# A change to a kernel

A Trainium2 kernel in raw Bass. Each change is traced through the code before it is run; then its result is given, and at the end why.

## The inputs

From the reference program:

~~~python
kernel_name = 'mk_macaron_d1_jaxref_r8_b293f8'
~~~

The reference program's inputs, by name, type and shape:

~~~text
L0_attn_x: float32 [2, 2048, 128]
L0_attn_rope_cos: float32 [508, 4]
L0_attn_rope_sin: float32 [508, 4]
L0_attn_wq: float32 [128, 128]
L0_attn_wk: float32 [128, 128]
L0_attn_wv: float32 [128, 128]
L0_attn_wo: float32 [128, 128]
L0_attn_q_norm_w: float32 [8]
L0_attn_k_norm_w: float32 [8]
L0_ffn_gate_w: float32 [8, 128]
L0_ffn_w_gate: float32 [8, 128, 176]
L0_ffn_w_up: float32 [8, 128, 176]
L0_ffn_w_down: float32 [8, 176, 128]
L0_ffn_sw_gate: float32 [128, 176]
L0_ffn_sw_up: float32 [128, 176]
L0_ffn_sw_down: float32 [176, 128]
L0_ffn_shared_gate_w: float32 [1, 128]
~~~

## The kernel

This version passes the check below. Parts that the changes do not touch are left out, as marked.

~~~python
from contextlib import ExitStack
import concourse.bass as bass
from concourse import mybir
F32 = mybir.dt.float32
F32R = mybir.dt.float32r
BF16 = mybir.dt.bfloat16
ALU = mybir.AluOpType
ACT = mybir.ActivationFunctionType
AX = mybir.AxisListType
P = 128
D = 128
BATCH, SEQ = 2, 2048
T = BATCH * SEQ
NT = T // P
BLK = 512
NB = T // BLK
TPB = BLK // P
BPS = SEQ // BLK
# ... lines 19 to 21 left out
CH = -(-R // P)
HEADS, HD = 16, 8
HD1 = HD + 1
BH = BATCH * HEADS
PATCH = 508
KT = SEQ // P
LN_EPS, RMS_EPS = 1e-5, 1e-6
BUFS = 3
# ... lines 30 to 33 left out
MR = 3
# ... lines 35 to 40 left out
def build(nc, x_in, rope_cos, rope_sin, wq, wk, wv, wo, q_norm_w, k_norm_w, gate_w, w_gate, w_up,
# ... lines 42 to 50 left out
    with ExitStack() as ctx:
# ... lines 52 to 55 left out
        ps = ctx.enter_context(nc.psum_tensor("ps", [P, 8, BLK], F32))
# ... lines 57 to 65 left out
        block_rows = sb("block_rows", [P, NB, P])
# ... lines 67 to 82 left out
        with ExitStack() as weights_ctx:
            raw_w = [weights_ctx.enter_context(nc.sbuf_tensor("raw_" + w, [P, CH * P], F32))
                     for w in ("wgate", "wup", "wdown")]
            load_phase(nc, sem, sb, locals())
            norm_phase(nc, sem, "n1", ps, x, stats, xnT, ident, gateT, logits,
                       split=list(zip(raw_w, (wgate, wup, wdown))))
# ... lines 89 to 92 left out
        qkv_phase(nc, sem, ps, xnT, (wqT, wkT, wvT), norm_w, head_mean, block_rows, swap, rope,
# ... lines 94 to 96 left out
        output_phase(nc, sem, ps, x, stats, woT, block_rows, o_rows, den_rows)
# ... lines 98 to 101 left out
def load_phase(nc, sem, sb, g):
    ps, ident, raw_w = g["ps"], g["ident"], g["raw_w"]
# ... lines 104 to 109 left out
    turned = sem("ld_turned")
    copied = sem("ld_copied")
    lows = sem("ld_lows")
    with ExitStack() as tmp:
# ... lines 114 to 126 left out
        def _(sp):
# ... lines 128 to 138 left out
            for i, t in enumerate(("rope_cos", "rope_sin")):
                head = P - first_turned
                sp.dma_start(raw_rope[first_turned:P, i, 0, :], g[t][0:head, :]).then_inc(consts, 16)
                sp.dma_start(raw_rope[:, i, 1:TPB, :],
# ... lines 143 to 146 left out
        def _(pool):
# ... lines 148 to 159 left out
            pool.dma_start(g["block_rows"][:], g["c_block_rows"]).then_inc(loaded, 16)
# ... lines 161 to 164 left out
        def _(act):
# ... lines 166 to 170 left out
            for i, w in enumerate(("wgate", "wup", "wdown")):
                act.wait_ge(w_loaded[i], 16 * (2 if i < 2 else 3))
                hi = g[w][HI][:] if i < 2 else g[w][HI][:].rearrange("p c d -> p (c d)")
                act.activation(hi, raw_w[i][:], ACT.Copy).then_inc(rounded, 1)
        @block.tensor
        def _(pe):
            pe.wait_ge(consts, 16 * 16)
            for i in range(4):
                pe.transpose(ps[:, i, 0:D], raw[:, i, :], ident[:]).then_inc(turned, 1)
            pe.transpose(ps[:, 4, 0:E + 1], raw_gate[:], ident[0:E + 1, 0:E + 1]).then_inc(turned, 1)
            pe.matmul(ps[:, 5, 0:2], dim_rows[:], raw_nw[:], start=True, stop=True).then_inc(turned, 1)
            for i in range(2):
                for n in range(TPB):
                    last = pe.transpose(ps[0:HD // 2, 6 + i, n * P:(n + 1) * P], raw_rope[:, i, n, :], ident[:])
                last.then_inc(turned, 1)
            pe.wait_ge(lows, 4)
            for i in range(2):
                pe.wait_ge(copied, 7 + i)
                pe.matmul(ps[:, i, :], pair_rows[:, i, :], ropeT[:, i, :], start=True, stop=True).then_inc(turned, 1)
        @block.vector
        def _(dve):
# ... lines 192 to 204 left out
            dve.wait_ge(turned, 6)
            small = [(g[w], ps[:, i, 0:D]) for i, w in enumerate(("wqT", "wkT", "wvT"))]
            small.append((g["gateT"], ps[:, 4, 0:E + 1]))
            for parts, made in small:
                dve.tensor_copy(parts[HI][:, 0:made.shape[-1]], made).then_inc(copied, 1)
            dve.tensor_copy(g["woT"][:], ps[:, 3, 0:D]).then_inc(copied, 1)
            dve.tensor_scalar(g["norm_w"][:, 0:1], ps[:, 5, 0:1], float(HD) ** -0.5, None, ALU.mult).then_inc(copied, 1)
            for i in range(2):
                dve.wait_ge(turned, 7 + i)
                dve.tensor_copy(ropeT[:, i, :], ps[0:HD // 2, 6 + i, :]).then_inc(copied, 1)
            dve.wait_ge(copied, 4)
            for parts, made in small:
                n = made.shape[-1]
                dve.tensor_tensor(parts[LO][:, 0:n], made, parts[HI][:, 0:n].bitcast(F32), ALU.subtract).then_inc(lows, 1)
# ... lines 219 to 221 left out
            for i in range(2):
                dve.wait_ge(turned, 9 + i)
# ... lines 224 to 228 left out
def norm_phase(nc, sem, tag, ps, x, stats, xnT, ident, gateT=None, logits=None,
               split=()):
    step = sem(tag + "_step")
    rooted = sem(tag + "_rooted")
    normed = sem(tag + "_normed")
    turned = sem(tag + "_turned")
# ... lines 235 to 240 left out
    TURNED, SCORED, BACK, BANKS = 0, 3, 5, 3
    NE = E + 1
    with ExitStack() as tmp:
# ... lines 244 to 248 left out
        mean = tb("mean", [P, NT])
        between = tb("between", [P, NT])
        spread = tb("spread", [P, NT])
        var = tb("var", [P, NT])
        std = tb("std", [P, NT])
        rstd = tb("rstd", [P, NT])
        xn = tb("xn", [P, 2, TPB, D])
# ... lines 256 to 258 left out
        def _(dve):
            even, odd = stats[:, :, 0:3], stats[:, :, 3:6]
            dve.tensor_tensor(total[:], even[:, :, 1], odd[:, :, 1], ALU.add).then_inc(step, 1)
            dve.tensor_tensor(diff[:], even[:, :, 1], odd[:, :, 1], ALU.subtract).then_inc(step, 1)
            dve.tensor_tensor(within[:], even[:, :, 2], odd[:, :, 2], ALU.add).then_inc(step, 1)
            dve.wait_ge(step, 3)
            dve.scalar_tensor_tensor(between[:], diff[:], 0.25, diff[:], ALU.mult, ALU.mult).then_inc(step, 1)
            dve.tensor_scalar(spread[:], within[:], 1.0 / D, LN_EPS, ALU.mult, ALU.add).then_inc(step, 1)
            dve.tensor_scalar(mean[:], total[:], 0.5, None, ALU.mult).then_inc(step, 1)
            dve.wait_ge(step, 6)
            dve.tensor_tensor(var[:], between[:], spread[:], ALU.add).then_inc(step, 1)
            dve.wait_ge(rooted, 1)
            dve.reciprocal(rstd[:], std[:]).then_inc(step, 1)
            dve.wait_ge(step, 8)
            def low(b):
                dve.wait_ge(rounded, b + 1)
                cols = slice(b * BLK, (b + 1) * BLK)
                dve.tensor_tensor(xnT[LO][:, cols], ps[:, TURNED + b % BANKS, :], xnT[HI][:, cols].bitcast(F32),
                                  ALU.subtract).then_inc(rest, 1)
            for b in range(NB):
                if b >= 2:
                    dve.wait_ge(turned, b - 1)
                for j in range(TPB):
                    n = b * TPB + j
                    last = dve.tensor_scalar(xn[:, b % 2, j, :], x[:, n, :], mean[:, n:n + 1], rstd[:, n:n + 1],
                                             ALU.subtract, ALU.mult)
                last.then_inc(normed, 1)
                if b >= 1:
                    low(b - 1)
            low(NB - 1)
        @block.tensor
        def _(pe):
# ... lines 291 to 298 left out
            def turn_back(b):
# ... lines 300 to 302 left out
                for j in range(TPB):
                    last = pe.transpose(ps[:, BACK + b % 2, j * NE:(j + 1) * NE], scoresT[:, b % 2, j * P:(j + 1) * P],
                                        ident[0:NE, 0:NE])
                last.then_inc(back, 1)
            for b in range(NB + 4):
                if b < NB:
                    pe.wait_ge(normed, b + 1)
                    if b >= BANKS:
                        pe.wait_ge(rest, b - BANKS + 1)
                    for j in range(TPB):
                        last = pe.transpose(ps[:, TURNED + b % BANKS, j * P:(j + 1) * P], xn[:, b % 2, j, :], ident[:])
                    last.then_inc(turned, 1)
                if gateT is not None and 2 <= b < NB + 2:
# ... lines 316 to 319 left out
        def _(act):
            act.wait_ge(step, 7)
            act.activation(std[:], var[:], ACT.Sqrt).then_inc(rooted, 1)
            for b in range(NB + 4):
                if b < NB:
                    act.wait_ge(turned, b + 1)
                    act.activation(xnT[HI][:, b * BLK:(b + 1) * BLK], ps[:, TURNED + b % BANKS, :], ACT.Copy).then_inc(rounded, 1)
                if gateT is not None and 2 <= b < NB + 2:
# ... lines 328 to 331 left out
                    act.activation(scoresT[:, n % 2, :], ps[0:NE, SCORED + n % 2, :], ACT.Copy).then_inc(scored_kept, 1)
                if gateT is not None and b >= 4:
                    n = b - 4
                    act.wait_ge(back, n + 1)
                    act.activation(logits[:, n * TPB:(n + 1) * TPB, :],
                                   ps[:, BACK + n % 2, 0:TPB * NE].rearrange("p (n e) -> p n e", e=NE),
                                   ACT.Copy).then_inc(kept, 1)
        if split:
            @block.gpsimd
            def _(pool):
                for raw, parts in split:
                    hi, lo = (a[:] if len(a.shape) == 2 else a[:].rearrange("p c d -> p (c d)") for a in parts)
                    pool.tensor_tensor(lo, raw[:], hi.bitcast(F32), ALU.subtract)
def routing_phase(nc, sem, tag, ps, logits, rank, identb, combT):
    step = sem(tag + "_step")
    shifted = sem(tag + "_shifted")
    exped = sem(tag + "_exped")
    split = sem(tag + "_split")
    turned = sem(tag + "_turned")
    kept = sem(tag + "_kept")
    NE = E + 1
    with ExitStack() as tmp:
# ... lines 354 to 365 left out
        parts = tb("parts", [P, NT, 3, NE], BF16)
# ... lines 367 to 370 left out
        def _(dve):
            count = [0]
            def then(ins):
                count[0] += 1
                ins.then_inc(step, 1)
                dve.wait_ge(step, count[0])
            lg = logits[:, :, 0:E]
            then(dve.tensor_reduce(top[:, 0, :], lg, AX.X, ALU.max))
            dve.tensor_tensor(ex[:], lg, wide(top[:, 0, :]), ALU.subtract).then_inc(shifted, 1)
            dve.wait_ge(exped, 2)
            then(dve.tensor_reduce(top[:, 1, :], ex[:], AX.X, ALU.add))
            then(dve.reciprocal(top[:, 2, :], top[:, 1, :]))
            then(dve.tensor_tensor(prob[:], ex[:], wide(top[:, 2, :]), ALU.mult))
            then(dve.tensor_reduce(top[:, 0, :], prob[:], AX.X, ALU.max))
            then(dve.tensor_tensor(key[:], prob[:], wide(top[:, 0, :]), ALU.is_equal))
            then(dve.tensor_tensor(key[:], key[:], rank[:].unsqueeze(1).broadcast_to([P, NT, E]), ALU.mult))
            then(dve.tensor_reduce(top[:, 3, :], key[:], AX.X, ALU.max))
            then(dve.tensor_tensor(first[:], key[:], wide(top[:, 3, :]), ALU.is_equal))
            then(dve.scalar_tensor_tensor(rest[:], first[:], -2.0, prob[:], ALU.mult, ALU.add))
            then(dve.tensor_reduce(top[:, 1, :], rest[:], AX.X, ALU.max))
            then(dve.tensor_tensor(key[:], rest[:], wide(top[:, 1, :]), ALU.is_equal))
            then(dve.tensor_tensor(key[:], key[:], rank[:].unsqueeze(1).broadcast_to([P, NT, E]), ALU.mult))
            then(dve.tensor_reduce(top[:, 3, :], key[:], AX.X, ALU.max))
# ... lines 394 to 401 left out
            then(dve.tensor_copy(parts[:, :, 0, :], comb[:]))
            then(dve.tensor_tensor(resid[:], comb[:], parts[:, :, 0, :], ALU.subtract))
            then(dve.tensor_copy(parts[:, :, 1, :], resid[:]))
            dve.tensor_tensor(parts[:, :, 2, :], resid[:], parts[:, :, 1, :], ALU.subtract).then_inc(split, 1)
        @block.scalar
        def _(act):
# ... lines 408 to 410 left out
            for b in range(NB):
                act.wait_ge(turned, b + 1)
                act.activation(combT[:, b * BLK:(b + 1) * BLK],
                               ps[0:3 * NE, b % 2, :].bitcast(BF16)[:, 0:BLK], ACT.Copy).then_inc(kept, 1)
        @block.tensor
        def _(pe):
            pe.wait_ge(split, 1)
            for b in range(NB):
                if b >= 2:
                    pe.wait_ge(kept, b - 1)
                for j in range(TPB):
                    last = pe.transpose(ps[0:3 * NE, b % 2, :].bitcast(BF16)[:, j * P:(j + 1) * P],
                                        parts[:, b * TPB + j, :, :].rearrange("p a e -> p (a e)"), identb[:])
                last.then_inc(turned, 1)
def expert_phase(nc, sem, tag, ps, x, xnT, wgate, wup, wdown, expert_rows, combT, ident, stats=None,
# ... lines 426 to 428 left out
    spread = sem(tag + "_spread")
# ... lines 430 to 436 left out
    turned = sem(tag + "_turned")
    added = sem(tag + "_added")
    stored = sem(tag + "_stored")
# ... lines 440 to 444 left out
    with ExitStack() as tmp:
# ... lines 446 to 454 left out
        def over_blocks(eng, first, turn):
            first()
            with eng.Fori(0, NB // 2 - 1) as it:
                for par in range(2):
                    turn(it * 2 + par, par, False)
            turn(NB - 2, 0, False)
            turn(NB - 1, 1, True)
        @block.tensor
        def _(pe):
            def up(blk, par, c):
                n, i, cols = blk * CH + c, (par + c) % 2, slice(c * P, (c + 1) * P)
# ... lines 466 to 468 left out
                for bank, w, done in ((GATE, wgate, gated), (UP, wup, upped)):
# ... lines 470 to 472 left out
                    last.then_inc(done, 1)
                pe.matmul(ps[:, SPREAD + i, :], expert_rows[:, cols], combT[:, tokens],
                          start=True, stop=True).then_inc(spread, 1)
            def down(blk, par, c):
# ... lines 477 to 479 left out
                at = slot[par * CH + c]
                for m, (wp, hp) in enumerate(PASSES):
                    last = pe.matmul(ps[:, Y, :], wdown[wp][0:rows[c], c, :], hidden[hp][0:rows[c], at, :],
# ... lines 483 to 489 left out
            def turn(blk, par, last):
                for c in range(3, CH + 3):
                    if c < CH:
                        up(blk, par, c)
                    elif not last:
                        up(blk + 1, 1 - par, c - CH)
                    if c - 2 < CH:
                        down(blk, par, c - 2)
                    elif not last:
                        down(blk + 1, 1 - par, c - 2 - CH)
                pe.wait_ge(summed_kept, blk + 1 + PRIME)
                pe.wait_ge(added, blk + PRIME)
                for j in range(TPB):
                    tr = pe.transpose(ps[:, YT, j * P:(j + 1) * P], yT[:, j * P:(j + 1) * P], ident[:])
                tr.then_inc(turned, 1)
            over_blocks(pe, first, turn)
        @block.scalar
        def _(act):
            def gate(blk, par, c):
                i = (par + c) % 2
                act.wait_ge(gated, blk * CH + c + 1)
                act.activation(silu[:, i, :], ps[:, GATE + i, :], ACT.Silu).then_inc(silued, 1)
            def round_hidden(blk, par, c):
                act.wait_ge(weighted, blk * CH + c + 1)
                act.activation(hidden[HI][:, slot[par * CH + c], :], full[:, (par + c) % 2, :], ACT.Copy).then_inc(rounded, 1)
# ... lines 515 to 518 left out
            def turn(blk, par, last):
                for c in range(1, CH + 1):
                    if c + 1 < CH:
                        gate(blk, par, c + 1)
                    elif not last:
                        gate(blk + 1, 1 - par, c + 1 - CH)
                    if c < CH:
                        round_hidden(blk, par, c)
                    elif not last:
                        round_hidden(blk + 1, 1 - par, 0)
                act.wait_ge(summed, blk + 1)
                act.activation(yT[:], ps[:, Y, :], ACT.Copy).then_inc(summed_kept, 1)
            prime(act, summed_kept)
            over_blocks(act, first, turn)
        @block.vector
        def _(dve):
            def weigh(blk, par, c):
                n, i = blk * CH + c, (par + c) % 2
# ... lines 537 to 540 left out
                dve.wait_ge(spread, n + 1)
# ... lines 542 to 547 left out
            def turn(blk, par, last):
                for c in range(3, CH + 3):
                    if c < CH:
                        weigh(blk, par, c)
                    elif not last:
                        weigh(blk + 1, 1 - par, c - CH)
                dve.wait_ge(turned, blk + 1)
                tiles = x[:, bass.ds(blk * TPB, TPB), :].rearrange("p n d -> p (n d)")
                dve.scalar_tensor_tensor(tiles, ps[:, YT, :], 0.5, tiles, ALU.mult, ALU.add).then_inc(added, 1)
                if stats is not None:
                    dve.wait_ge(added, blk + 1 + PRIME)
                    for j in range(TPB):
                        dve.bn_stats(stats[:, bass.ds(blk * TPB + j, 1), :].rearrange("p n s -> p (n s)"),
                                     x[:, bass.ds(blk * TPB + j, 1), :].rearrange("p n d -> p (n d)"))
            prime(dve, added)
            over_blocks(dve, first, turn)
        @block.gpsimd
        def _(pool):
            with pool.Fori(0, NB // 2) as it:
                for n2 in range(2 * CH):
                    pool.wait_ge(rounded, it * 2 * CH + n2 + 1)
                    pool.tensor_tensor(hidden[LO][:, slot[n2], :], full[:, n2 % 2, :],
                                       hidden[HI][:, slot[n2], :].bitcast(F32), ALU.subtract).then_inc(hidden_ready, 1)
        if out_dram is not None:
            @block.sync
            def _(sp):
                with sp.Fori(0, NB) as blk:
                    sp.wait_ge(added, blk + 1 + PRIME)
                    sp.dma_start(out_dram[:, bass.ds(blk * TPB, TPB), :],
                                 x[:, bass.ds(blk * TPB, TPB), :]).then_inc(stored, 16)
                sp.wait_ge(stored, 16 * NB)
def qkv_phase(nc, sem, ps, xnT, weights, norm_w, head_mean, block_rows, swap, rope, ident, v, q_rows,
              k_rows):
    projected = sem("qk_projected")
    v_projected = sem("qk_v_projected")
    v_kept = sem("qk_v_kept")
    squared = sem("qk_squared")
    meaned = sem("qk_meaned")
    eps_set = sem("qk_eps_set")
    rooted = sem("qk_rooted")
    inverted = sem("qk_inverted")
    turned = sem("qk_turned")
    turned_kept = sem("qk_turned_kept")
    spread = sem("qk_spread")
    spread_kept = sem("qk_spread_kept")
    normed = sem("qk_normed")
    swapped = sem("qk_swapped")
    cosed = sem("qk_cosed")
    sined = sem("qk_sined")
    roped = sem("qk_roped")
    part0 = sem("qk_part0")
    rest1 = sem("qk_rest1")
    part1 = sem("qk_part1")
    part2 = sem("qk_part2")
    stored = [sem(f"qk_stored{i}") for i in range(2)]
# ... lines 603 to 609 stand in the diff
        def tb(name, shape, dt=F32):
            return tmp.enter_context(nc.sbuf_tensor("qk_" + name, shape, dt))
        eps = tb("eps", [P, 1])
        sq = tb("sq", [P, 2, 2, BLK])
        root = tb("root", [P, FACTORS])
        inv = tb("inv", [P, FACTORS])
        invT = tb("invT", [FACTORS, P])
        rstd = tb("rstd", [P, 2, 2, BLK])
        qn = tb("qn", [P, 2, 2, BLK])
        left = tb("left", [P, 2, 2, BLK])
        parts = tb("parts", [P, 2, 2, 3, BLK], BF16)
        block = tmp.enter_context(nc.Block())
        @block.tensor
        def _(pe):
            def project(m):
                cols = ORDER[m] * BLK
                for i in range(2):
                    if m >= 2:
                        pe.wait_ge(normed, 2 * (m - 2) + i + 1)
                    for n, (wp, xp) in enumerate(PASSES):
                        last = pe.matmul(ps[:, QK + 2 * (m % 2) + i, :], weights[i][wp][:], xnT[xp][:, cols:cols + BLK],
                                         start=(n == 0), stop=(n == len(PASSES) - 1))
                    last.then_inc(projected, 1)
            def project_v(m):
                if m >= 1:
                    pe.wait_ge(v_kept, m)
                for j in range(TPB):
                    tokens = slice(ORDER[m] * BLK + j * P, ORDER[m] * BLK + (j + 1) * P)
                    for n, (xp, wp) in enumerate(PASSES):
                        last = pe.matmul(ps[:, V, j * D:(j + 1) * D], xnT[xp][:, tokens], weights[2][wp][:],
                                         start=(n == 0), stop=(n == len(PASSES) - 1))
                last.then_inc(v_projected, 1)
            def mean(m):
                if m >= 1:
                    pe.wait_ge(rooted, m)
                for i in range(2):
                    pe.wait_ge(squared, 2 * m + i + 1)
                    for j in range(TPB):
                        at = (i * TPB + j) * HEADS
                        last = pe.matmul(ps[:, MEAN, at:at + HEADS], sq[:, m % 2, i, j * P:(j + 1) * P], head_mean[:],
                                         start=True, stop=True)
# ... lines 651 to 660 stand in the diff
                pe.wait_ge(inverted, m + 1)
                pe.transpose(ps[:, MEAN, FACTORS:2 * FACTORS], inv[:], ident[:]).then_inc(turned, 1)
# ... lines 663 to 737 stand in the diff
                                             rstd[:, par, i, :], ALU.mult, ALU.mult).then_inc(normed, 1)
                if m < len(turned_blocks):
                    for i in range(2):
                        dve.wait_ge(normed, 2 * m + i + 1)
                        dve.tensor_tensor(left[:, par, i, :], qn[:, par, i, :], rope[:, 0, :], ALU.mult).then_inc(cosed, 1)
                    for i in range(2):
                        dve.wait_ge(swapped, 2 * m + i + 1)
                        dve.tensor_tensor(rstd[:, par, i, :], ps[:, SWAP, :], rope[:, 1, :], ALU.mult).then_inc(sined, 1)
                    for i in range(2):
                        dve.wait_ge(cosed, 2 * m + i + 1)
# ... lines 748 to 762 stand in the diff
                for i in range(2):
                    pool.wait_ge(part1, 2 * m + i + 1)
                    pool.tensor_tensor(parts[:, m % 2, i, 2, :], left[:, m % 2, i, :], parts[:, m % 2, i, 1, :],
                                       ALU.subtract).then_inc(part2, 1)
        @block.sync
        def _(sp):
            for m in range(NB):
                b, n = divmod(ORDER[m], BPS)
                for i, rows in enumerate((q_rows, k_rows)):
                    sp.wait_ge(part2, 2 * m + i + 1)
                    heads = rows[b * HEADS:(b + 1) * HEADS, :, :, n * BLK:(n + 1) * BLK]
                    sp.dma_start(heads.rearrange("h d j t -> (h d) j t"), parts[:, m % 2, i, :, :]).then_inc(stored[m % 2], 16)
            for i in range(2):
                sp.wait_ge(stored[i], 16 * NB)
def attention_phase(nc, sem, ps, v, identb, q, k, vals, q_rows, k_rows, o_rows, den_rows):
    CHUNKS = SEQ // BLK
    STEPS = KT * CHUNKS
    AHEAD, LAG = 2, 11
    TURNS = BH - AHEAD
    assert TURNS % BUFS == 0 and STEPS % BUFS == 1
    qk_loaded = [sem(f"at_qk_loaded{i}") for i in range(BUFS)]
    max_scored = sem("at_max_scored")
    max_reduced = sem("at_max_reduced")
    max_step = sem("at_max_step")
# ... lines 787 to 795 left out
    SUM_DMAS, LOAD_DMAS = 2 * CHUNKS, 6
    assert PAIRS == [(a, b) for a in range(3) for b in range(3 - a)]
    VSTEPS = 5
    with ExitStack() as tmp:
        def tb(name, shape, dt=F32):
            return tmp.enter_context(nc.sbuf_tensor("at_" + name, shape, dt))
        prob = tb("prob", [P, PROBS, CHUNKS, BLK])
        mx = tb("mx", [P, KT, CHUNKS])
        neg = tb("neg", [P, KT])
        res = tb("res", [P, KT])
        mparts = tb("mparts", [P, MR, KT], BF16)
# ... lines 807 to 809 left out
        S, M, O, X = 0, 3, 6, 7
        @block.gpsimd
        def _(pool):
# ... lines 813 to 820 left out
            with pool.Fori(0, BH // BUFS - 1) as it:
                for i in range(BUFS):
                    replace(it * BUFS + i, i)
            for h in range((BH // BUFS - 1) * BUFS, BH - BUFS):
                replace(h, h % BUFS)
        @block.sync
        def _(sp):
# ... lines 828 to 838 left out
            def store_sums(h):
                sp.wait_ge(sums_kept, h + 1 + PRIME)
                for c in range(CHUNKS):
# ... lines 842 to 844 left out
            def turn(h, i):
                place_maxima(h + 1, (i + 1) % BUFS)
                sp.wait_ge(weighed, (h + 1) * KT + PRIME)
                load(h + BUFS, i)
                store_sums(h)
# ... lines 850 to 853 left out
            with sp.Fori(0, BH // BUFS - 1) as it:
                for i in range(BUFS):
                    turn(it * BUFS + i, i)
            for h in range((BH // BUFS - 1) * BUFS, BH):
                if h < BH - BUFS:
                    turn(h, h % BUFS)
                else:
                    if h < BH - 1:
                        place_maxima(h + 1, (h + 1) % BUFS)
                    store_sums(h)
            sp.wait_ge(sums_stored, 16 * SUM_DMAS * BH + PRIME)
        @block.scalar
        def _(act):
            def exps(h, i, g):
                for c in range(CHUNKS):
                    n = h * STEPS + g * CHUNKS + c
                    act.wait_ge(scored, n + 1)
                    act.activation(prob[:, g % PROBS, c, :], ps[:, S + (i + g * CHUNKS + c) % BUFS, :],
                                   ACT.Exp).then_inc(exped, 1)
            def keep_sums(h):
                act.wait_ge(weighed, (h + 1) * KT + PRIME)
                act.wait_ge(sums_stored, 16 * SUM_DMAS * h + PRIME)
                act.activation(sums[:], ps[:, O, :], ACT.Copy).then_inc(sums_kept, 1)
            def keep_maxima(h):
                act.wait_ge(max_turned, h + 1 + PRIME)
                if not (isinstance(h, int) and h == 0):
                    act.wait_ge(max_placed, 16 * h)
                act.activation(mrows[:], ps[0:MR * KT, X, 0:P], ACT.Copy).then_inc(max_kept, 1)
            def turn(h, i, last=False):
                for g in range(1, KT):
# ... lines 884 to 890 stand in the diff
                    exps(h + 1, i + 1, 0)
                keep_sums(h)
            prime(act, sums_kept)
            keep_maxima(0)
            exps(0, 0, 0)
            with act.Fori(0, TURNS // BUFS) as it:
                for i in range(BUFS):
                    turn(it * BUFS + i, i)
            turn(BH - 2, (BH - 2) % BUFS)
            turn(BH - 1, (BH - 1) % BUFS, last=True)
        @block.tensor
        def _(pe):
            def maxima(h, i, j):
                n, c = h * STEPS + j, j % CHUNKS
                if not (isinstance(n, int) and n < BUFS):
                    pe.wait_ge(max_reduced, n - BUFS + 1)
                pe.matmul(ps[:, M + (i + j) % BUFS, :], q[i][0:MROW, (j // CHUNKS) * P:(j // CHUNKS + 1) * P],
                          k[i][0:MROW, c * BLK:(c + 1) * BLK], start=True, stop=True).then_inc(max_scored, 1)
            def turn_maxima(h):
                pe.wait_ge(max_step, (h + 1) * VSTEPS)
                pe.matmul(ps[0:MR * KT, X, 0:P], mparts[:].rearrange("p a t -> p (a t)"), identb[:],
                          start=True, stop=True).then_inc(max_turned, 1)
            def scores(h, i, g, c):
                n = h * STEPS + g * CHUNKS + c
                if not (isinstance(n, int) and n < BUFS):
                    pe.wait_ge(exped, n - BUFS + 1)
                pe.matmul(ps[:, S + (i + g * CHUNKS + c) % BUFS, :], k[i][:, g * P:(g + 1) * P],
                          q[i][:, c * BLK:(c + 1) * BLK], start=True, stop=True).then_inc(scored, 1)
            def weigh(h, i, g):
                pe.wait_ge(exped, h * STEPS + (g + 1) * CHUNKS)
                if g == 0:
                    pe.wait_ge(values_placed, h + 1)
                    pe.wait_ge(sums_kept, h + PRIME)
                for c in range(CHUNKS):
                    last = pe.matmul(ps[32 * c:32 * c + 32, O, :], vals[i][:, g, :], prob[:, g % PROBS, c, :],
                                     start=(g == 0), stop=(g == KT - 1), skip_group_check=True)
                last.then_inc(weighed, 1)
            def turn(h, i, loads=None, last=False):
                nxt, far = (i + 1) % BUFS, (i + AHEAD) % BUFS
                for g in range(1, KT + 1):
                    if g == LAG + 1 and loads is not None:
                        pe.wait_ge(qk_loaded[far], 16 * LOAD_DMAS * loads)
                    if g == KT and not last:
                        pe.wait_ge(max_placed, 16 * (h + 2))
                    for c in range(CHUNKS):
                        if g < KT:
                            scores(h, i, g, c)
                        elif not last:
                            scores(h + 1, nxt, 0, c)
                        if g <= LAG and not last:
                            maxima(h + 1, nxt, (KT - LAG + g - 1) * CHUNKS + c)
# ... lines 942 to 956 stand in the diff
            with pe.Fori(0, TURNS // BUFS) as it:
                for i in range(BUFS):
                    turn(it * BUFS + i, i, loads=it + 1 + (i + AHEAD) // BUFS)
            turn(BH - 2, (BH - 2) % BUFS)
# ... lines 961 to 988 stand in the diff
    inverted = sem("op_inverted")
    spread = sem("op_spread")
    divided = sem("op_divided")
    projected = sem("op_projected")
    added = sem("op_added")
    SPREAD, OUT = 0, 2
    assert BH * BPS == P
    with ExitStack() as tmp:
        def tb(name, shape):
            return tmp.enter_context(nc.sbuf_tensor("op_" + name, shape, F32))
        o = tb("o", [P, NB, BLK])
        den = tb("den", [P, BLK])
        inv = tb("inv", [P, BLK])
        oT = tb("oT", [P, 2, BLK])
        block = tmp.enter_context(nc.Block())
        def load(eng, blk):
            b, n = divmod(blk, BPS)
            eng.dma_start(o[:, blk, :], o_rows[b * HEADS:(b + 1) * HEADS, :, n * BLK:(n + 1) * BLK]).then_inc(loaded[blk % 2], 16)
        @block.sync
        def _(sp):
            sp.dma_start(den[:], den_rows.rearrange("h a (n t) -> (h a n) t", n=BPS)).then_inc(den_loaded, 16)
            for blk in range(0, NB, 2):
                load(sp, blk)
                sp.wait_ge(loaded[0], 16 * (blk // 2 + 1))
        @block.scalar
        def _(act):
            for blk in range(1, NB, 2):
# ... lines 1016 to 1018 left out
        def _(dve):
            dve.wait_ge(den_loaded, 16)
            dve.reciprocal(inv[:], den[:]).then_inc(inverted, 1)
            for blk in range(NB + 1):
                if blk < NB:
                    dve.wait_ge(loaded[blk % 2], 16 * (blk // 2 + 1))
                    dve.wait_ge(spread, blk + 1)
                    if blk >= 2:
                        dve.wait_ge(projected, blk - 1)
                    dve.tensor_tensor(oT[:, blk % 2, :], o[:, blk, :], ps[:, SPREAD + blk % 2, :], ALU.mult).then_inc(divided, 1)
                if blk >= 1:
                    n = blk - 1
                    dve.wait_ge(projected, n + 1)
                    tiles = x[:, n * TPB:(n + 1) * TPB, :].rearrange("p n d -> p (n d)")
                    dve.tensor_tensor(tiles, ps[:, OUT + n % 2, :], tiles, ALU.add).then_inc(added, 1)
                    dve.wait_ge(added, n + 1)
                    for j in range(n * TPB, (n + 1) * TPB):
                        dve.bn_stats(stats[:, j, :], x[:, j, :])
        @block.tensor
        def _(pe):
            pe.wait_ge(inverted, 1)
            for blk in range(NB + 1):
                if blk < NB:
                    if blk >= 2:
                        pe.wait_ge(divided, blk - 1)
                    pe.matmul(ps[:, SPREAD + blk % 2, :], block_rows[:, blk, :], inv[:], start=True, stop=True).then_inc(spread, 1)
                if blk >= 1:
# ... lines 1046 to 1049 left out
                    for j in range(TPB):
                        last = pe.matmul(ps[:, OUT + n % 2, j * D:(j + 1) * D], oT[:, n % 2, j * P:(j + 1) * P], woT[:],
                                         start=True, stop=True)
                    last.then_inc(projected, 1)
# ... lines 1054 to 1057 left out
def _constants():
# ... lines 1059 to 1062 left out
    return {
        "ident": np.eye(P, dtype=np.float32),
        "expert_rows": (expert[:, None] == col[None, :] // I).astype(np.float32),
        "block_rows": np.stack([row[:, None] == (b * HEADS + row[None, :] // HD) * BPS + n
                                for b in range(BATCH) for n in range(BPS)], axis=1).astype(np.float32),
# ... lines 1068 to 1072 left out
        "head_mean": (row[:, None] // HD == np.arange(HEADS)[None, :]).astype(np.float32) / HD,
# ... lines 1074 to 1094 left out
~~~

## The check

Each version is built for the chip and then run in the instruction-level simulator with its race detector on. The run must end, and the outputs must be finite and agree with the reference within bounds. A version can fail by a data race, a semaphore race, a deadlock, NaN or inf, wrong values, a read of memory that it has not written, or a refusal by the build. The simulator fills memory that was never written with NaN and refuses most reads of bytes that still belong to an earlier tile.

## Change 1, to the kernel above

~~~diff
--- before.py
+++ after.py
@@ -603,7 +603,9 @@
     turned_blocks = [b * BPS + BPS - 1 for b in range(BATCH)]
     ORDER = turned_blocks + [n for n in range(NB) if n not in turned_blocks]
     assert len(turned_blocks) <= 2
-    QK, V, SWAP, MEAN, BACK = 0, 4, 5, 6, 7
+    QK, V, MEAN = 0, 4, 6
+    BACK = (7, 5)
+    SWAP = BACK[1]
     FACTORS = 2 * HEADS * TPB
     assert FACTORS == P and (BATCH, BPS) == (2, TPB)
     with ExitStack() as tmp:
@@ -651,10 +653,12 @@
                 last.then_inc(meaned, 1)
             def spread_back(m, i):
                 pe.wait_ge(turned_kept, m + 1)
-                if m or i:
-                    pe.wait_ge(spread_kept, 2 * m + i)
+                if m >= 1:
+                    pe.wait_ge(spread_kept, 2 * (m - 1) + i + 1)
+                    if m - 1 < len(turned_blocks) and BACK[i] == SWAP:
+                        pe.wait_ge(sined, 2 * m)
                 for j in range(TPB):
-                    last = pe.matmul(ps[:, BACK, j * P:(j + 1) * P], block_rows[:, i * TPB + j, :], invT[:],
+                    last = pe.matmul(ps[:, BACK[i], j * P:(j + 1) * P], block_rows[:, i * TPB + j, :], invT[:],
                                      start=True, stop=True)
                 last.then_inc(spread, 1)
             def turn_factors(m):
@@ -663,75 +667,83 @@
             def exchange(m):
                 for i in range(2):
                     pe.wait_ge(normed, 2 * m + i + 1)
-                    if m or i:
-                        pe.wait_ge(sined, 2 * m + i)
+                    pe.wait_ge(spread_kept, 2 * m + 2)
+                    if i:
+                        pe.wait_ge(sined, 2 * m + 1)
                     pe.matmul(ps[:, SWAP, :], swap[:], qn[:, m % 2, i, :], start=True, stop=True).then_inc(swapped, 1)
-            for m in range(NB + 1):
-                if m < NB:
-                    project(m)
-                if m >= 1:
-                    turn_factors(m - 1)
-                if m < NB:
-                    project_v(m)
-                if m >= 1:
-                    spread_back(m - 1, 0)
-                if m < NB:
-                    mean(m)
-                if m >= 1:
-                    spread_back(m - 1, 1)
-                if 1 <= m < 1 + len(turned_blocks):
-                    exchange(m - 1)
+            project(0)
+            project_v(0)
+            for m in range(NB):
+                mean(m)
+                if m < NB - 1:
+                    project(m + 1)
+                turn_factors(m)
+                spread_back(m, 0)
+                spread_back(m, 1)
+                if m < NB - 1:
+                    project_v(m + 1)
+                if m < len(turned_blocks):
+                    exchange(m)
         @block.scalar
         def _(act):
-            def keep_spread(m, i):
-                act.wait_ge(spread, 2 * m + i + 1)
-                act.activation(rstd[:, m % 2, i, :], ps[:, BACK, :], ACT.Copy).then_inc(spread_kept, 1)
+            def square(m, i):
+                act.wait_ge(projected, 2 * m + i + 1)
+                act.activation(sq[:, m % 2, i, :], ps[:, QK + 2 * (m % 2) + i, :], ACT.Square).then_inc(squared, 1)
+            def keep_v(m):
+                act.wait_ge(v_projected, m + 1)
+                b, n = divmod(ORDER[m], BPS)
+                act.activation(v[:, b, :, n * TPB:(n + 1) * TPB, :].rearrange("p h t d -> p t h d"),
+                               ps[:, V, :].rearrange("p (t h d) -> p t h d", t=TPB, h=HEADS),
+                               ACT.Copy).then_inc(v_kept, 1)
             act.wait_ge(eps_set, 1)
-            for m in range(NB + 1):
-                if m < NB:
-                    for i in range(2):
-                        act.wait_ge(projected, 2 * m + i + 1)
-                        act.activation(sq[:, m % 2, i, :], ps[:, QK + 2 * (m % 2) + i, :], ACT.Square).then_inc(squared, 1)
+            square(0, 0)
+            square(0, 1)
+            keep_v(0)
+            for m in range(NB):
+                act.wait_ge(meaned, m + 1)
                 if m >= 1:
-                    act.wait_ge(turned, m)
+                    act.wait_ge(inverted, m)
+                act.activation(root[:].rearrange("p (i h j) -> p i h j", i=2, h=HEADS),
+                               ps[:, MEAN, 0:FACTORS].rearrange("p (i j h) -> p i h j", i=2, j=TPB),
+                               ACT.Sqrt, bias=eps[:]).then_inc(rooted, 1)
+                if m < NB - 1:
+                    square(m + 1, 0)
+                act.wait_ge(turned, m + 1)
+                if m >= 1:
+                    act.wait_ge(spread, 2 * m)
+                act.activation(invT[:], ps[:, MEAN, FACTORS:2 * FACTORS], ACT.Copy).then_inc(turned_kept, 1)
+                if m < NB - 1:
+                    square(m + 1, 1)
+                for i in range(2):
+                    act.wait_ge(spread, 2 * m + i + 1)
+                    act.activation(rstd[:, m % 2, i, :], ps[:, BACK[i], :], ACT.Copy).then_inc(spread_kept, 1)
+                if m < NB - 1:
+                    keep_v(m + 1)
+                for i in range(2):
+                    act.wait_ge(roped if m < len(turned_blocks) else normed, 2 * m + i + 1)
                     if m >= 2:
-                        act.wait_ge(spread, 2 * (m - 1))
-                    act.activation(invT[:], ps[:, MEAN, FACTORS:2 * FACTORS], ACT.Copy).then_inc(turned_kept, 1)
-                if m < NB:
-                    act.wait_ge(v_projected, m + 1)
-                    b, n = divmod(ORDER[m], BPS)
-                    act.activation(v[:, b, :, n * TPB:(n + 1) * TPB, :].rearrange("p h t d -> p t h d"),
-                                   ps[:, V, :].rearrange("p (t h d) -> p t h d", t=TPB, h=HEADS),
-                                   ACT.Copy).then_inc(v_kept, 1)
-                if m >= 1:
-                    keep_spread(m - 1, 0)
-                if m < NB:
-                    act.wait_ge(meaned, m + 1)
-                    if m >= 1:
-                        act.wait_ge(inverted, m)
-                    act.activation(root[:].rearrange("p (i h j) -> p i h j", i=2, h=HEADS),
-                                   ps[:, MEAN, 0:FACTORS].rearrange("p (i j h) -> p i h j", i=2, j=TPB),
-                                   ACT.Sqrt, bias=eps[:]).then_inc(rooted, 1)
-                if m >= 1:
-                    keep_spread(m - 1, 1)
-                if m >= 1:
-                    for i in range(2):
-                        done = roped if m - 1 < len(turned_blocks) else normed
-                        act.wait_ge(done, 2 * (m - 1) + i + 1)
-                        if m >= 3:
-                            act.wait_ge(stored[(m - 1) % 2], 16 * 2 * ((m - 1) // 2))
-                        act.activation(parts[:, (m - 1) % 2, i, 0, :], qn[:, (m - 1) % 2, i, :], ACT.Copy).then_inc(part0, 1)
+                        act.wait_ge(stored[m % 2], 16 * 2 * (m // 2))
+                    act.activation(parts[:, m % 2, i, 0, :], qn[:, m % 2, i, :], ACT.Copy).then_inc(part0, 1)
         @block.vector
         def _(dve):
-            def invert(m):
+            def split(m):
+                par = m % 2
+                for i in range(2):
+                    dve.wait_ge(part0, 2 * m + i + 1)
+                    dve.tensor_tensor(left[:, par, i, :], qn[:, par, i, :], parts[:, par, i, 0, :],
+                                      ALU.subtract).then_inc(rest1, 1)
+                for i in range(2):
+                    dve.wait_ge(rest1, 2 * m + i + 1)
+                    dve.tensor_copy(parts[:, par, i, 1, :], left[:, par, i, :]).then_inc(part1, 1)
+            dve.memset(eps[:], RMS_EPS).then_inc(eps_set, 1)
+            for m in range(NB):
+                par = m % 2
                 dve.wait_ge(rooted, m + 1)
                 if m >= 1:
                     dve.wait_ge(turned, m)
                 dve.reciprocal(inv[:], root[:]).then_inc(inverted, 1)
-            dve.memset(eps[:], RMS_EPS).then_inc(eps_set, 1)
-            invert(0)
-            for m in range(NB):
-                par = m % 2
+                if m >= 1:
+                    split(m - 1)
                 for i in range(2):
                     dve.wait_ge(spread_kept, 2 * m + i + 1)
                     dve.scalar_tensor_tensor(qn[:, par, i, :], ps[:, QK + 2 * par + i, :], norm_w[:, i:i + 1],
@@ -748,15 +760,7 @@
                         dve.wait_ge(sined, 2 * m + i + 1)
                         dve.tensor_tensor(qn[:, par, i, :], left[:, par, i, :], rstd[:, par, i, :],
                                           ALU.add).then_inc(roped, 1)
-                if m < NB - 1:
-                    invert(m + 1)
-                for i in range(2):
-                    dve.wait_ge(part0, 2 * m + i + 1)
-                    dve.tensor_tensor(left[:, par, i, :], qn[:, par, i, :], parts[:, par, i, 0, :],
-                                      ALU.subtract).then_inc(rest1, 1)
-                for i in range(2):
-                    dve.wait_ge(rest1, 2 * m + i + 1)
-                    dve.tensor_copy(parts[:, par, i, 1, :], left[:, par, i, :]).then_inc(part1, 1)
+            split(NB - 1)
         @block.gpsimd
         def _(pool):
             for m in range(NB):
@@ -884,7 +888,7 @@
                     if not (isinstance(h, int) and h == 0 and g < PROBS):
                         act.wait_ge(weighed, h * KT + max(g - PROBS, -1) + 1 + PRIME)
                     exps(h, i, g)
-                    if g == LAG + 2 and not last:
+                    if g == LAG + 3 and not last:
                         keep_maxima(h + 1)
                 if not last:
                     act.wait_ge(weighed, (h + 1) * KT - PROBS + 1 + PRIME)
@@ -942,15 +946,15 @@
                         elif g > LAG and loads is not None:
                             maxima(h + AHEAD, far, (g - LAG - 1) * CHUNKS + c)
                     weigh(h, i, g - 1)
-                    if g == LAG + 1 and not last:
+                    if g == LAG + 2 and not last:
                         turn_maxima(h + 1)
             prime(pe, weighed, max_turned)
             for h in range(AHEAD):
                 pe.wait_ge(qk_loaded[h], 16 * LOAD_DMAS)
                 for j in range(STEPS if h == 0 else (KT - LAG) * CHUNKS):
                     maxima(h, h, j)
-                if h == 0:
-                    turn_maxima(0)
+                    if h == 1 and j == 2 * CHUNKS:
+                        turn_maxima(0)
             pe.wait_ge(max_placed, 16)
             for c in range(CHUNKS):
                 scores(0, 0, 0, c)
@@ -961,28 +965,36 @@
             turn(BH - 1, (BH - 1) % BUFS, last=True)
         @block.vector
         def _(dve):
-            def maxima(h, i):
-                for j in range(STEPS):
-                    dve.wait_ge(max_scored, h * STEPS + j + 1)
-                    dve.tensor_reduce(mx[:, j // CHUNKS, j % CHUNKS:j % CHUNKS + 1], ps[:, M + (i + j) % BUFS, :],
-                                      AX.X, ALU.max).then_inc(max_reduced, 1)
+            def reduce(h, i, j):
+                dve.wait_ge(max_scored, h * STEPS + j + 1)
+                dve.tensor_reduce(mx[:, j // CHUNKS, j % CHUNKS:j % CHUNKS + 1], ps[:, M + (i + j) % BUFS, :],
+                                  AX.X, ALU.max).then_inc(max_reduced, 1)
+            def turn(h, i, last=False):
+                for j in range(VSTEPS - 1, STEPS):
+                    reduce(h, i, j)
                 at = h * VSTEPS
                 dve.wait_ge(max_reduced, h * STEPS + STEPS)
                 dve.tensor_reduce(neg[:], mx[:], AX.X, ALU.max, negate=True).then_inc(max_step, 1)
-                dve.wait_ge(max_step, at + 1)
                 dve.wait_ge(max_turned, h + PRIME)
-                dve.tensor_copy(mparts[:, 0, :], neg[:]).then_inc(max_step, 1)
-                dve.wait_ge(max_step, at + 2)
-                dve.tensor_tensor(res[:], neg[:], mparts[:, 0, :], ALU.subtract).then_inc(max_step, 1)
-                dve.wait_ge(max_step, at + 3)
-                dve.tensor_copy(mparts[:, 1, :], res[:]).then_inc(max_step, 1)
-                dve.wait_ge(max_step, at + 4)
-                dve.tensor_tensor(mparts[:, 2, :], res[:], mparts[:, 1, :], ALU.subtract).then_inc(max_step, 1)
+                for step in range(1, VSTEPS):
+                    dve.wait_ge(max_step, at + step)
+                    if not last:
+                        reduce(h + 1, (i + 1) % BUFS, step - 1)
+                    if step == 1:
+                        dve.tensor_copy(mparts[:, 0, :], neg[:]).then_inc(max_step, 1)
+                    elif step == 2:
+                        dve.tensor_tensor(res[:], neg[:], mparts[:, 0, :], ALU.subtract).then_inc(max_step, 1)
+                    elif step == 3:
+                        dve.tensor_copy(mparts[:, 1, :], res[:]).then_inc(max_step, 1)
+                    else:
+                        dve.tensor_tensor(mparts[:, 2, :], res[:], mparts[:, 1, :], ALU.subtract).then_inc(max_step, 1)
+            for j in range(VSTEPS - 1):
+                reduce(0, 0, j)
             with dve.Fori(0, TURNS // BUFS) as it:
                 for i in range(BUFS):
-                    maxima(it * BUFS + i, i)
+                    turn(it * BUFS + i, i)
             for h in range(TURNS, BH):
-                maxima(h, h % BUFS)
+                turn(h, h % BUFS, last=(h == BH - 1))
 def output_phase(nc, sem, ps, x, stats, woT, block_rows, o_rows, den_rows):
     den_loaded = sem("op_den_loaded")
     loaded = [sem(f"op_loaded{i}") for i in range(2)]
~~~

### Trace

**Step 1. Inventory, in diff order.**
- QKV constants: QK banks 0-3, V 4, MEAN 6, BACK = (7, 5), SWAP = 5.
- `spread_back`: one bank per i, with new waits on `spread_kept` and `sined`.
- `exchange`: waits for `spread_kept` 2m+2, and for i=1 `sined` 2m+1.
- PE, ACT and DVE loops are reordered. `split` holds the residual work, moved one iteration later.
- Attention: `keep_maxima` moves from g=13 to g=14, `turn_maxima` from g=12 to g=13, and the prologue `turn_maxima(0)` moves into the h=1 loop at j=8.
- Attention DVE: four reductions of the next head are interleaved with the five `max_step` steps.

**Step 2. Bank 5, used for both spreading and swapping.** Can a swap overwrite a spread that ACT still reads?
- m=0: `spread_back(0,1)` fills bank 5 and ACT copies it, making `spread_kept` 2. `exchange(0)` waits for 2.
- The i=1 swap waits for `sined` 1, so DVE has read the i=0 swap.
- m=1: `spread_back(1,1)` waits for `spread_kept` 2 and `sined` 2, the last DVE read of block 0's swap.
- m=2: it waits for `spread_kept` 4 and `sined` 4.
- m=3 and later: no exchange happened in the block before, so `spread_kept >= 2*(m-1)+2` suffices.

Bank 7 waits for `spread_kept` 2(m-1)+1. Neither bank has two engines at once.

**Step 3. Bank 6, MEAN.** PE writes columns 0:128, ACT reads them, PE transposes into 128:256, ACT reads those.
- `turn_factors(m)` waits for `inverted` m+1. DVE reaches that after `rooted` m+1, so the ACT read is over.
- `mean(m+1)` follows `spread_back(m,·)`, which waited for `turned_kept` m+1, and it also waits for `rooted` m+1.

Both column ranges share the bank, and each hand-over has a completion semaphore.

**Step 4. QK and V banks, and `sq`.**
- `project(m+1)` waits for `normed` of block m-1, whose DVE read is the last. Block m-1's squares came earlier: `squared` → `meaned` → `rooted` → `inverted` → `turned` → `spread_kept` → `normed`.
- `square(m+1,0)` rewrites sq[(m+1)%2], last read by `mean(m-1)`. ACT has already waited for `meaned` m+1.
- `project_v(m+1)` waits for `v_kept` m+1, given by `keep_v(m)`.

**Step 5. `root`, `inv`, `invT`.**
- `root` is rewritten after `inverted` m.
- `inv` is rewritten after `turned` m.
- `invT` is rewritten after `spread` 2m, meaning both spreads of block m-1.

The m=0 cases skip these waits, and nothing has read the buffers by then. The `eps` memset still precedes use through `eps_set`.

**Step 6. `rstd`, `qn`, `left`, `parts` under the delayed `split`.** Could a double buffer be rewritten too soon?
- `rstd` for block m: ACT's own part0 for m-2 waited for `roped` (m-2 below 2) or `normed`, so DVE's last use is complete.
- `qn` for block m=2: `split(0)` ran in iteration 1 and waited for `part0` 2. Its subtraction is followed by a wait on `rest1`.
- `left`: `split(2)` waits for `part0` 5 and 6. ACT issued those after `stored[0]` 32, and those stores follow Pool's `part2` reads of left[0]. The same holds for later blocks.
- `parts` 0, 1 and 2 are rewritten behind the same `stored` wait. At m=7 the wait is 16·2·3 = 96 on stored[1], the sum of six full DMAs for blocks 1, 3 and 5.

Block m's own DMAs cannot fill that count before the first wait, since they need `part0` of block m. The final `16 * NB` = 128 equals four blocks of 32.

**Step 7. QKV liveness.** Trip m=0:
- PE: project, project_v, mean. ACT: two squares, v, root.
- PE `project(1)` has no `normed` wait. DVE inverts, PE transposes, ACT keeps `invT` after `square(1,0)`, whose projection is issued ahead of the transpose.
- PE then issues both spreads and `project_v(1)`, matching ACT's `keep_v(1)`. Exchange, `sined` and `roped` follow, then ACT part0.

Middle trip m=4: DVE waits for `rooted` 5. ACT gives it after part0 of block 3, which needs `normed` 8 from DVE iteration 3 and stores of block 1. Block 1's `split` ran in DVE iteration 2. PE `project(5)` needs `normed` 8, also done.

Last trip m=7: no projection or square; `split(7)` follows the loop and Pool and SP finish. No cycle appears.

**Step 8. Attention DVE, `mx` and the counts.** Does reducing head h+1 destroy `mx` of h?
- The reduction into `neg` increments `max_step`, and `reduce(h+1,·,0)` follows `wait_ge(max_step, at + 1)`. It writes mx[:,0,0] only then.
- j=0..3 are done in the steps, and `turn(h+1)` starts at `VSTEPS - 1` = 4. Each head still gives 64 increments, and the wait `h * STEPS + STEPS` matches.
- The bank is (i+j)%3 on both sides, and 64 mod 3 = 1 keeps the rotation.
- `mparts` is still rewritten only after `max_turned` h+PRIME. Steps 2 to 4 wait for at+2 to at+4, which cover res and mparts dependencies.
- DVE's last head, 31, skips next-head reductions; head 30 still reduces j=0..3 of head 31.

**Step 9. Attention liveness on PE.** With BUFS=3, maxima(h+2, j) needs reductions through j-3.
- g=12 issues j=0..3; j=3 needs reduction 0, in DVE step 1, whose gate is `turn_maxima(h)` of the earlier turn.
- g=13 issues j=4..7; j=7 needs reduction 4. That comes after DVE completes all five steps of h+1 and enters turn h+2. Its steps do not need `turn_maxima(h+1)`.
- So `max_step` (h+2)·5 is reached. Steps' reductions 0..3 need only `max_scored` from g=12 and g=13, issued before `turn_maxima`.

For h=30, `loads` is None; DVE is last at 31 and needs no further score.

**Step 10. `turn_maxima` and `keep_maxima` order.** PE transposes at the end of g=13. ACT keeps after exps g=14, whose scores PE issues after that transpose. PE needs `max_placed` 16(h+2) only at g=16, and scores at g=15 need exps through g=14 at most, before the keep. Bank 7 is safe because the previous `max_placed` wait implies `max_kept`.

**Step 11. Prologue.** maxima(1, j=8) needs reduction 5 of head 1, available in DVE turn(1). `turn_maxima(0)` then finds `max_step` 5. It now also depends on `qk_loaded[1]`; SP's prologue order at 850 to 853 is left out, so whether load 1 precedes the first placement is not visible. The printed lines show no obstacle.

**Step 12. Weighing.** The riskiest new access is bank 5 serving both spread and swap; `pe.wait_ge(sined, 2 * m)` and `pe.wait_ge(spread_kept, 2 * m + 2)` close it. The early `mx` rewrite is closed by `max_step` at+1. The residual doubt is the unseen SP prologue. A pass is expected.

Verdict before the run: it passes the check (chance of passing: 88 in 100).

### Result

The version passed the check.

## Why change 1 passed

A near version deadlocked:

~~~text
DeadlockException: Deadlock detected!
simulate(): machine quiescent with 15 timeline(s) still parked — deadlock:
  Core 0: PE waits for DVE, DVE waits for PE.
  The program has branches, so an instruction said to be still to come may never run.
  Core 0: PE is stuck at I-10109 (Matmult, kernel.py:915): at_max_step (Sem181) is 1 and m
~~~

From that version to this one:

~~~diff
--- before.py
+++ after.py
@@ -954,6 +954,6 @@
                 for j in range(STEPS if h == 0 else (KT - LAG) * CHUNKS):
                     maxima(h, h, j)
-                if h == 0:
-                    turn_maxima(0)
+                    if h == 1 and j == 2 * CHUNKS:
+                        turn_maxima(0)
             pe.wait_ge(max_placed, 16)
             for c in range(CHUNKS):
~~~

The easiest place to break is the attention prologue. The changed DVE `turn(0)` makes `max_step` 1 with `neg`, then puts `reduce(h + 1, (i + 1) % BUFS, step - 1)` ahead of each remaining step. The four steps of head 0 after the first therefore need `max_scored` 65 to 68 in turn, which come from `maxima(1, 1, 0)` to `maxima(1, 1, 3)`.

The near version called `turn_maxima(0)` when the h=0 loop had ended. PE then waited for `max_step` 5 with no matmul of head 1 issued, while DVE waited for `max_scored` 65. The message fits exactly: PE waits for DVE, DVE waits for PE, and `at_max_step` is 1.

Here `if h == 1 and j == 2 * CHUNKS:` places the call after `maxima(1, 1, 8)`. That matmul waits for `max_reduced` 70, so head 1's reduction 5 is done. DVE has by then left all five steps of head 0, and the wait for 5 is already met. The h=1 loop runs j=0 to 19, so j=8 is reached.

In the loop, g=12 issues head h+2's j=0 to 3 before `turn_maxima(h + 1)` at g=13. The rule, from the code, is that PE must issue every matmul DVE's steps consume before it blocks on those steps. The older DVE code had no next-head reduction between its steps.

On a chip. No chip run of this version is shown, and a pass in the simulator leaves that open.

The trace in hindsight. The forecast was right. Steps 8, 9 and 11 decide it. Step 11 has the right counts for j=8 but never says what the placement prevents.

Step 9 is false in "need only max_scored from g=12 and g=13": j=0 to 3 are all issued at g=12.

Step 10 is false in "scores at g=15 need exps through g=14 at most, before the keep": with BUFS 3, c=3 of g=15 needs the first exp of g=15, which ACT issues after the keep. No cycle follows, since the keep's `max_turned` is given at the end of g=13.

Step 11 left open the unprinted SP prologue and the new dependence on `qk_loaded[1]`; the run shows no block there.

To carry over. When one engine's step chain gains work that consumes the next iteration's products, check in the prologue as well as the loop that the producer issues those products before it waits for the chain's last step.
